# A change to a kernel

A Trainium2 kernel in Tile for eight cores. Each change is traced through the code before it is run; then its result is given, and at the end why.

## The inputs

From the reference program:

~~~python
kernel_name = 'mk_cond_resid_d2_seqx_r4_bbf4a2'
~~~

The reference program's inputs, by name, type and shape, before any split over the cores:

~~~text
x: bfloat16 [4, 512, 256]
cond_8: bfloat16 [4, 8]
L0_cond_weight: bfloat16 [8, 256, 256]
L0_cond_mask: bfloat16 [256, 256]
L0_cond_bias: bfloat16 [256]
L1_cond_skill_gate: bfloat16 [8, 256, 1024]
L1_cond_skill_up: bfloat16 [8, 256, 1024]
L1_cond_skill_down: bfloat16 [8, 1024, 256]
L1_cond_shared_gate: bfloat16 [256, 1024]
L1_cond_shared_up: bfloat16 [256, 1024]
L1_cond_shared_down: bfloat16 [1024, 256]
~~~

## The kernel

This version passes the check below.

~~~python
import concourse.bass as bass
import concourse.tile as tile
from concourse import mybir, masks
from concourse.kernels.custom_comms.operand import get_peer_info
from concourse.libnrt import PhysicalAddress
BF = mybir.dt.bfloat16
F32 = mybir.dt.float32
ACTF = mybir.ActivationFunctionType
ALU = mybir.AluOpType
AX = mybir.AxisListType
ET = mybir.EngineType
def input_shard_spec():
    return {
        "x": (("core_a", "core_b"), "hbm", None),
        "L0_cond_weight": (None, ("core_a", "core_b", "hbm"), None),
        "L0_cond_mask": (("core_a", "core_b", "hbm"), None),
    }
def _rank0(arm):
    base = arm.pa.phys - arm.pa.phys % 8
    want = arm.logical - arm.logical % 8
    for k in range(8):
        pa = PhysicalAddress.from_phys(base + k, node_id=arm.pa.node_id)
        if pa.to_logical() == want:
            return pa
    raise AssertionError("no rank 0 on this chip")
def kernel(tc, ins, outs):
    nc = tc.nc
    x = ins["x"][0]
    cond = ins["cond_8"]
    W = ins["L0_cond_weight"]
    mask = ins["L0_cond_mask"]
    bias = ins["L0_cond_bias"]
    sg, su, sd = ins["L1_cond_skill_gate"], ins["L1_cond_skill_up"], ins["L1_cond_skill_down"]
    hg, hu, hd = ins["L1_cond_shared_gate"], ins["L1_cond_shared_up"], ins["L1_cond_shared_down"]
    out = outs[0]
    with (
        tc.sbuf_pool(name="sb", bufs=1) as sb,
        tc.psum_pool(name="ps", bufs=1) as ps,
    ):
        W_sb = sb.tile([128, 2, 256], BF, name="W_sb")
        mask_sb = sb.tile([128, 256], BF, name="mask_sb")
        call = sb.tile([128, 4, 8], BF, name="call")
        x_sb = sb.tile([128, 2, 256], BF, name="x_sb")
        bias_sb = sb.tile([128, 2], BF, name="bias_sb")
        wt = []
        COLS = [[(0, 256), (256, 256), (512, 512)]] + 2 * [[(0, 512), (512, 512)]]
        for n in range(3):
            cols = COLS[n]
            g = [sb.tile([128, 2, w], BF, name=f"wg{n}_{c}") for c, w in cols]
            u = [sb.tile([128, 2, w], BF, name=f"wu{n}_{c}") for c, w in cols]
            d = sb.tile([128, 8, 256], BF, name=f"wd{n}")
            wt.append((g, u, d))
        wT_send = [sb.tile([128, 8, 32], BF, name=f"wT_send{k}") for k in range(2)]
        wT_all = [sb.tile([128, 8, 32], BF, name=f"wT_all{k}") for k in range(2)]
        PIECES = [(0, 0, 256), (1, 0, 192), (1, 192, 64)]
        mine = [sb.tile([128, 256], BF, name=f"mine{j}") for j in range(2)]
        every = [sb.tile([128, 7, 256], BF, name=f"every{j}") for j in range(2)]
        with tc.collective(
            replica_groups=[list(range(8))], shared_outs=[t[:] for t in (*wT_all, *every)], sems=5
        ) as cc, tc.manual_schedule(engines={ET.PE, ET.DVE, ET.Activation, ET.SP, ET.Pool}):
            nc.sync.dma_start(
                out=call[:].rearrange("p b g -> p (b g)"),
                in_=cond.rearrange("b g -> (b g)").unsqueeze(0).to_broadcast([128, 32]),
            )
            zz = sb.tile([128, 512], BF, name="zz")
            nc.vector.memset(zz[:], 0.0)
            nc.vector.memset(mask_sb[:], 0.0)
            nc.sync.dma_start(out=W_sb[:], in_=W.rearrange("(gh gl) o t -> (gl o) gh t", gl=4))
            nc.sync.dma_start(out=mask_sb[0:32, :], in_=mask[:, :])
            nc.sync.dma_start(out=x_sb[:], in_=x.rearrange("(j p) h -> p j h", j=2))
            warm = sb.tile([128, 1], BF, name="warm")
            nc.scalar.activation(out=warm[:], in_=zz[:, 0:1], func=ACTF.Gelu_apprx_tanh)
            def load_gu(n, M, which, b, eng=nc.sync):
                c, w = COLS[n][b]
                return eng.dma_start(
                    out=wt[n][which][b][:], in_=M.rearrange("(p k) i -> p k i", k=2)[:, :, c : c + w]
                )
            def load_d(n, D, eng=nc.sync):
                return eng.dma_start(out=wt[n][2][:], in_=D.rearrange("(k p) h -> p k h", p=128))
            load_gu(0, hg, 0, 0)
            load_gu(0, hu, 1, 0)
            load_gu(0, hg, 0, 1)
            load_gu(0, hu, 1, 1)
            with nc.allow_non_contiguous_dma(reason="256 elements"):
                nc.sync.dma_start(out=bias_sb[:], in_=bias.rearrange("(p k) -> p k", k=2))
            ident = sb.tile([128, 128], BF, name="ident")
            masks.make_identity(nc, ident[:])
            vpid = nc.vector.partition_id()
            dm = sb.tile([128, 32], BF, name="dm")
            sel = sb.tile([128, 4], BF, name="sel")
            with nc.allow_low_precision(reason="sums of one 1 and 0s"):
                nc.vector.tensor_reduce(
                    out=sel[:], in_=ident[:].rearrange("p (a o) -> p a o", a=4), axis=AX.X, op=ALU.add
                )
                nc.vector.tensor_reduce(
                    out=dm[:], in_=ident[:].rearrange("p (a o) -> p o a", a=4), axis=AX.X, op=ALU.add
                )
            pz = ps.tile([128, 512], F32, name="pA")
            def dummy(n, w=512):
                for _ in range(n):
                    nc.tensor.matmul(pz[:, 0:w], lhsT=zz[:, 0:128], rhs=zz[:, 0:w], start=True, stop=True)
            dummy(4)
            dummy(2, 256)
            ysel = sb.tile([128, 8, 4], BF, name="ysel")
            nc.vector.tensor_mul(
                out=ysel[:], in0=call[:].rearrange("p b (h l) -> p (b h) l", l=4),
                in1=sel[:].unsqueeze(1).to_broadcast([128, 8, 4]),
            )
            yb = sb.tile([128, 4, 2], BF, name="yb")
            with nc.allow_low_precision(reason="sum of one bf16 and 0s"):
                nc.vector.tensor_reduce(out=yb[:], in_=ysel[:], axis=AX.X, op=ALU.add)
            R = [sb.tile([128, 4, 32], BF, name=f"R{gh}") for gh in range(2)]
            for gh in range(2):
                nc.vector.tensor_mul(
                    out=R[gh][:],
                    in0=dm[:].unsqueeze(1).to_broadcast([128, 4, 32]),
                    in1=yb[:, :, gh].unsqueeze(2).to_broadcast([128, 4, 32]),
                )
            pW = [ps.tile([128, 4, 16, 2], F32, name="pg", bufs=2) for k in range(2)]
            pM = [ps.tile([128, 16, 2], F32, name=f"po{1 + k}") for k in range(2)]
            mT = [sb.tile([128, 32], BF, name=f"mT{k}") for k in range(2)]
            cs = [slice(128 * tt, 128 * tt + 128) for tt in range(2)]
            for k in range(2):
                for tt in range(2):
                    nc.tensor.matmul(
                        pM[k][:, :, tt], lhsT=mask_sb[:, cs[tt]],
                        rhs=ident[:, 0:32].rearrange("p (m k) -> p k m", k=2)[:, k], start=True, stop=True,
                    )
                nc.scalar.copy(out=mT[k][:], in_=pM[k][:].rearrange("p m t -> p (m t)"))
            for k in range(2):
                for tt in range(2):
                    for gh in range(2):
                        nc.tensor.matmul(
                            pW[k][:, :, :, tt], lhsT=W_sb[:, gh, cs[tt]],
                            rhs=R[gh][:].rearrange("p b (m k) -> p k b m", k=2)[:, k],
                            start=(gh == 0), stop=(gh == 1),
                        )
                ev = nc.vector.tensor_mul(
                    out=wT_send[k][:].rearrange("p (b q) o -> p b q o", q=2),
                    in0=pW[k][:].rearrange("p b m t -> p b (m t)").unsqueeze(2).to_broadcast([128, 4, 2, 32]),
                    in1=mT[k][:].unsqueeze(1).unsqueeze(1).to_broadcast([128, 4, 2, 32]),
                )
                inc = cc.remote_dma_broadcast_einops(
                    wT_all[k][:], wT_send[k][:], remote_sem=cc.sems[3 + k], rearrange="R p S f -> S p R f"
                )
                if k == 0:
                    evacuated = ev
            held = load_gu(0, hg, 0, 2)
            tc.add_manual_dep(
                held.ins, evacuated.ins.name,
                mybir.DependencyInfo(mybir.DependencyClass.Sync, mybir.DependencyReason.DATA),
                reason="the exchange goes first on the DMA engines",
            )
            load_gu(0, hu, 1, 2)
            xT = [sb.tile([128, 2, 128], BF, name=f"xT{j}") for j in range(2)]
            for j in range(2):
                pT = ps.tile([128, 2, 128], F32, name="pu", bufs=2)
                for tt in range(2):
                    nc.tensor.matmul(
                        pT[:, tt], lhsT=x_sb[:, j, 128 * tt : 128 * tt + 128], rhs=ident[:], start=True, stop=True
                    )
                if j == 0:
                    nc.scalar.copy(out=xT[j][:], in_=pT[:])
                else:
                    nc.vector.tensor_copy(out=xT[j][:], in_=pT[:])
            dummy(1)
            po = [ps.tile([128, w], F32, name=f"po{i}") for i, (_, _, w) in enumerate(PIECES)]
            cf = sb.tile([128, 8], F32, name="cf")
            nc.vector.tensor_copy(out=cf[:], in_=call[:, bass.ds(vpid // 2, 1), :].rearrange("p b g -> p (b g)"))
            mx = sb.tile([128, 8], F32, name="mx")
            ix = sb.tile([128, 8], mybir.dt.uint32, name="ix")
            nc.vector.max(out=mx[:], in_=cf[:])
            nc.vector.max_index(out=ix[:], in_max=mx[:], in_values=cf[:])
            dl = sb.tile([128, 1], F32, name="dl")
            nc.vector.tensor_sub(out=dl[:], in0=mx[:, 0:1], in1=mx[:, 1:2])
            e1 = nc.sync.value_load(ix[0:1, 0:1], min_val=0, max_val=7)
            e2 = nc.sync.value_load(ix[0:1, 1:2], min_val=0, max_val=7)
            G = [hg] + [sg[bass.ds(e, 1)].rearrange("o h i -> (o h) i") for e in (e1, e2)]
            U = [hu] + [su[bass.ds(e, 1)].rearrange("o h i -> (o h) i") for e in (e1, e2)]
            D = [hd] + [sd[bass.ds(e, 1)].rearrange("o h i -> (o h) i") for e in (e1, e2)]
            for n in (1, 2):
                for c in range(2):
                    load_gu(n, G[n], 0, c)
                    load_gu(n, U[n], 1, c)
                if n == 1:
                    load_d(0, D[0])
            load_d(1, D[1])
            load_d(2, D[2])
            bias_f = sb.tile([128, 2], F32, name="bias_f")
            nc.vector.tensor_copy(out=bias_f[:], in_=bias_sb[:])
            bias_bc = sb.tile([128, 256], BF, name="bias_bc")
            nc.sync.dma_start(out=bias_bc[:], in_=bias.rearrange("(a h) -> a h", a=1).to_broadcast([128, 256]))
            xb = sb.tile([128, 2, 256], F32, name="xb")
            nc.gpsimd.tensor_add(out=xb[:], in0=x_sb[:], in1=bias_bc[:].unsqueeze(1).to_broadcast([128, 2, 256]))
            px = [[ps.tile([128, 128], F32, name=nm, bufs=2) for nm in ("pg", "pu")] for k in range(2)]
            toks = [slice(128 * j, 128 * j + 128) for j in range(2)]
            for j in range(2):
                for k in range(2):
                    nc.tensor.matmul(
                        px[k][j][:], lhsT=x_sb[:, j].rearrange("p (m k) -> p k m", k=2)[:, k], rhs=ident[:],
                        start=True, stop=False,
                    )
            x1T = [sb.tile([128, 256], BF, name=f"x1T{k}") for k in range(2)]
            wv = [t[:].rearrange("p r (m t) -> p t (r m)", t=2) for t in wT_all]
            for k in range(2):
                cc.wait_inc(cc.sems[3 + k], inc, acquire=[wT_all[k][:]])
                for j in (1, 0):
                    for tt in range(2):
                        nc.tensor.matmul(
                            px[k][j][:], lhsT=wv[k][:, tt], rhs=xT[j][:, tt], start=False, stop=(tt == 1)
                        )
                nc.scalar.activation(
                    out=x1T[k][:, toks[1]], in_=px[k][1][:], func=ACTF.Identity, bias=bias_f[:, k : k + 1]
                )
                nc.vector.tensor_scalar(
                    out=x1T[k][:, toks[0]], in0=px[k][0][:], scalar1=bias_f[:, k : k + 1], scalar2=None, op0=ALU.add
                )
                for i, (j, c0, w) in enumerate(PIECES):
                    for tt in range(2):
                        nc.tensor.matmul(
                            po[i][:].rearrange("p (m k) -> p k m", k=2)[:, k], lhsT=xT[j][:, tt],
                            rhs=wv[k][:, tt, c0 // 2 : (c0 + w) // 2], start=(k == 0 and tt == 0), stop=False,
                        )
            th = sb.tile([128, 1], F32, name="th")
            nc.scalar.activation(out=th[:], in_=dl[:], func=ACTF.Tanh, scale=0.5)
            wsel = [sb.tile([128, 1], F32, name=f"wsel{i}") for i in range(2)]
            for i, s in enumerate((0.5, -0.5)):
                nc.vector.tensor_scalar(out=wsel[i][:], in0=th[:], scalar1=s, scalar2=0.5, op0=ALU.mult, op1=ALU.add)
            def down(i, n, last=False):
                j, c0, w = PIECES[i]
                for k in range(8):
                    nc.tensor.matmul(
                        po[i][:], lhsT=acts[n][k // 2][:, k % 2, 128 * j : 128 * j + 128],
                        rhs=wt[n][2][:, k, c0 : c0 + w], start=False, stop=(last and k == 7),
                    )
            def evac(i):
                j, c0, w = PIECES[i]
                nc.vector.tensor_add(out=mine[j][:, c0 : c0 + w], in0=po[i][:], in1=xb[:, j, c0 : c0 + w])
            def gate_up(n, ip, which, dst, ks):
                b = max(b for b, (c, w) in enumerate(COLS[n]) if c <= 256 * ip)
                for k2 in range(2):
                    c0 = 256 * ip + 128 * k2 - COLS[n][b][0]
                    for k in ks:
                        nc.tensor.matmul(
                            dst[:, k2], lhsT=wt[n][which][b][:, k, c0 : c0 + 128], rhs=x1T[k][:],
                            start=(k == 0 and (k2 == 0 or len(ks) == 2)),
                            stop=(k == 1 and (k2 == 1 or len(ks) == 2)),
                        )
            acts = []
            for n in range(3):
                acts.append([])
                for ip in range(4):
                    pg, pu = [ps.tile([128, 2, 256], F32, name=nm, bufs=2) for nm in ("pg", "pu")]
                    if n == 0 and ip == 0:
                        for k in range(2):
                            gate_up(n, ip, 0, pg, (k,))
                            gate_up(n, ip, 1, pu, (k,))
                    else:
                        gate_up(n, ip, 0, pg, (0, 1))
                        gate_up(n, ip, 1, pu, (0, 1))
                    h = sb.tile([128, 2, 256], BF, name="h", bufs=3)
                    nc.scalar.activation(out=h[:], in_=pg[:], func=ACTF.Gelu_apprx_tanh)
                    a = sb.tile([128, 2, 256], BF, name=f"a{n}{ip}")
                    if n == 0:
                        nc.vector.tensor_mul(out=a[:], in0=h[:], in1=pu[:])
                    else:
                        nc.vector.scalar_tensor_tensor(
                            out=a[:], in0=h[:], scalar=wsel[n - 1][:, 0:1], in1=pu[:], op0=ALU.mult, op1=ALU.mult
                        )
                    acts[n].append(a)
                if n:
                    down(0, n - 1)
            down(0, 2, last=True)
            evac(0)
            for i in (1, 2):
                for n in range(3):
                    down(i, n, last=(n == 2))
                evac(i)
            rows = out.rearrange("b (q j p) h -> j p (b q) h", q=2, j=2)
            for arm in tc.SwitchCoreId([ET.Pool, ET.SP], n=128):
                rank = arm.logical % 8
                if rank == 0:
                    base = arm.pa.phys - arm.pa.phys % 8
                    n_in = [0, 0]
                    for k in range(8):
                        pa = PhysicalAddress.from_phys(base + k, node_id=arm.pa.node_id)
                        r = pa.to_logical() % 8
                        if r:
                            n_in[r // 4] += get_peer_info(pa, arm.pa).peer_dma_mask.bit_count()
                    cc.wait_entry_barrier(synchronizes=[e[:] for e in every])
                    nc.sync.dma_start(out=rows[0][:, 0], in_=mine[0][:])
                    cc.wait_inc(cc.sems[0], sum(n_in), acquire=[every[0][:]])
                    nc.sync.dma_start(out=rows[0][:, 1:8], in_=every[0][:])
                    nc.sync.dma_start(out=rows[1][:, 0], in_=mine[1][:])
                    for d, part in enumerate((slice(0, 3), slice(3, 7))):
                        cc.wait_inc(cc.sems[1 + d], 2 * n_in[d], acquire=[every[1][:, part]])
                        nc.sync.dma_start(out=rows[1][:, part.start + 1 : part.stop + 1], in_=every[1][:, part])
                else:
                    to = _rank0(arm)
                    peer = get_peer_info(arm.pa, to)
                    for i, (j, c0, w) in enumerate(PIECES):
                        cc.remote_dma(
                            every[j][:, rank - 1, c0 : c0 + w], mine[j][:, c0 : c0 + w],
                            remote_sem=cc.sems[1 + rank // 4 if j else 0],
                            pid=peer.peer_pid, routing_id=peer.peer_routing_id, dma_engine_mask=peer.peer_dma_mask,
                        )
~~~

## The check

Each version is built for the chip and then run in the instruction-level simulator with its race detector on. The run must end, and the outputs must be finite and agree with the reference within bounds. A version can fail by a data race, a semaphore race, a deadlock, NaN or inf, wrong values, a read of memory that it has not written, or a refusal by the build. The simulator fills memory that was never written with NaN and refuses most reads of bytes that still belong to an earlier tile. Tile gives a tile its slot at its first write; tiles of one tag take their slots in the order in which the code first writes them, while other ready work may be reordered; a deadlock over slots is found when the kernel is built.

## Change 1, to the kernel above

~~~diff
--- before.py
+++ after.py
@@ -43,11 +43,12 @@
         x_sb = sb.tile([128, 2, 256], BF, name="x_sb")
         bias_sb = sb.tile([128, 2], BF, name="bias_sb")
         wt = []
-        COLS = [[(0, 256), (256, 256), (512, 512)]] + 2 * [[(0, 512), (512, 512)]]
+        COLS = (0, 512)
         for n in range(3):
-            cols = COLS[n]
-            g = [sb.tile([128, 2, w], BF, name=f"wg{n}_{c}") for c, w in cols]
-            u = [sb.tile([128, 2, w], BF, name=f"wu{n}_{c}") for c, w in cols]
+            g = [sb.tile([128, 2, 512], BF, name=f"wg{n}_{c}") for c in COLS]
+            u = [sb.tile([128, 2, 512], BF, name=f"wu{n}_{c}") for c in COLS]
+            if n == 0:
+                g[0], u[0] = [[sb.tile([128, 512], BF, name=f"w{a}0_0{k}") for k in range(2)] for a in "gu"]
             d = sb.tile([128, 8, 256], BF, name=f"wd{n}")
             wt.append((g, u, d))
         wT_send = [sb.tile([128, 8, 32], BF, name=f"wT_send{k}") for k in range(2)]
@@ -71,18 +72,19 @@
             warm = sb.tile([128, 1], BF, name="warm")
             nc.scalar.activation(out=warm[:], in_=zz[:, 0:1], func=ACTF.Gelu_apprx_tanh)
             def load_gu(n, M, which, b, eng=nc.sync):
-                c, w = COLS[n][b]
-                return eng.dma_start(
-                    out=wt[n][which][b][:], in_=M.rearrange("(p k) i -> p k i", k=2)[:, :, c : c + w]
-                )
+                src = M.rearrange("(p k) i -> p k i", k=2)[:, :, COLS[b] : COLS[b] + 512]
+                return eng.dma_start(out=wt[n][which][b][:], in_=src)
             def load_d(n, D, eng=nc.sync):
                 return eng.dma_start(out=wt[n][2][:], in_=D.rearrange("(k p) h -> p k h", p=128))
-            load_gu(0, hg, 0, 0)
-            load_gu(0, hu, 1, 0)
-            load_gu(0, hg, 0, 1)
-            load_gu(0, hu, 1, 1)
+            def load_half(M, which, k):
+                src = M.rearrange("(p k) i -> p k i", k=2)[:, k, 0:512]
+                nc.sync.dma_start(out=wt[0][which][0][k][:], in_=src)
+            load_half(hg, 0, 0)
+            load_half(hu, 1, 0)
             with nc.allow_non_contiguous_dma(reason="256 elements"):
                 nc.sync.dma_start(out=bias_sb[:], in_=bias.rearrange("(p k) -> p k", k=2))
+            load_half(hg, 0, 1)
+            load_half(hu, 1, 1)
             ident = sb.tile([128, 128], BF, name="ident")
             masks.make_identity(nc, ident[:])
             vpid = nc.vector.partition_id()
@@ -128,12 +130,12 @@
                     )
                 nc.scalar.copy(out=mT[k][:], in_=pM[k][:].rearrange("p m t -> p (m t)"))
             for k in range(2):
-                for tt in range(2):
-                    for gh in range(2):
+                for gh in range(2):
+                    for tt in range(2):
                         nc.tensor.matmul(
                             pW[k][:, :, :, tt], lhsT=W_sb[:, gh, cs[tt]],
                             rhs=R[gh][:].rearrange("p b (m k) -> p k b m", k=2)[:, k],
-                            start=(gh == 0), stop=(gh == 1),
+                            start=(gh == 0 and tt == 0), stop=(gh == 1 and tt == 1),
                         )
                 ev = nc.vector.tensor_mul(
                     out=wT_send[k][:].rearrange("p (b q) o -> p b q o", q=2),
@@ -145,13 +147,13 @@
                 )
                 if k == 0:
                     evacuated = ev
-            held = load_gu(0, hg, 0, 2)
+            held = load_gu(0, hg, 0, 1)
             tc.add_manual_dep(
                 held.ins, evacuated.ins.name,
                 mybir.DependencyInfo(mybir.DependencyClass.Sync, mybir.DependencyReason.DATA),
                 reason="the exchange goes first on the DMA engines",
             )
-            load_gu(0, hu, 1, 2)
+            load_gu(0, hu, 1, 1)
             xT = [sb.tile([128, 2, 128], BF, name=f"xT{j}") for j in range(2)]
             for j in range(2):
                 pT = ps.tile([128, 2, 128], F32, name="pu", bufs=2)
@@ -237,12 +239,12 @@
                 j, c0, w = PIECES[i]
                 nc.vector.tensor_add(out=mine[j][:, c0 : c0 + w], in0=po[i][:], in1=xb[:, j, c0 : c0 + w])
             def gate_up(n, ip, which, dst, ks):
-                b = max(b for b, (c, w) in enumerate(COLS[n]) if c <= 256 * ip)
+                w = wt[n][which][ip // 2]
                 for k2 in range(2):
-                    c0 = 256 * ip + 128 * k2 - COLS[n][b][0]
+                    c0 = 256 * (ip % 2) + 128 * k2
                     for k in ks:
                         nc.tensor.matmul(
-                            dst[:, k2], lhsT=wt[n][which][b][:, k, c0 : c0 + 128], rhs=x1T[k][:],
+                            dst[:, k2], lhsT=w[k][:, c0 : c0 + 128] if isinstance(w, list) else w[:, k, c0 : c0 + 128], rhs=x1T[k][:],
                             start=(k == 0 and (k2 == 0 or len(ks) == 2)),
                             stop=(k == 1 and (k2 == 1 or len(ks) == 2)),
                         )
~~~

### Trace

1. The diff in order.
 - `COLS` becomes `(0, 512)`. All gate and up tiles are `[128, 2, 512]`. For n == 0, `g[0]` and `u[0]` are replaced by lists of two `[128, 512]` tiles, names `wg0_00`, `wg0_01`, `wu0_00`, `wu0_01`.
 - `load_gu` slices 512 columns from `COLS[b]`. `load_half` loads one k of the first 512 columns. Four half loads replace four 256-column loads, with the bias load between the pairs.
 - The `pW` matmuls swap the tt and gh loops, with `start` only on the first of four and `stop` only on the last.
 - `held` and its partner use block 1 instead of block 2.
 - `gate_up` picks block `ip // 2`, and column `256 * (ip % 2) + 128 * k2`.

2. Tiles and names. The comprehension over "gu" returns two lists, assigned to `g[0]` and `u[0]` before `wt.append((g, u, d))`, so `wt[0][0][0]` is the list [wg0_00, wg0_01]. Do names collide? The plain tiles are `wg0_0`, `wg0_512`, `wu0_0`, `wu0_512`, all distinct from the four new names. The original `wg0_0` and `wu0_0` objects lose their references: nothing writes or reads them. A tile takes its slot at its first write, so they take none. Even if space were reserved, that is 2 x 2048 bytes per partition. Weights are about 36 KiB in all, far from the limit. No read can reach the unwritten pair, since `gate_up` and the loads go through `wt`.

3. Half loads. `M.rearrange("(p k) i -> p k i", k=2)[:, k, 0:512]` has shape [128, 512], and so does the destination. Partition p of `wg0_00` receives row 2p and of `wg0_01` row 2p+1, columns 0..511. The last dimension is contiguous, 1024-byte runs, on the SP queue with no cast. The calls are (hg,0,0), (hu,1,0), (hg,0,1), (hu,1,1): all four new tiles are written. The bias load keeps its `allow_non_contiguous_dma` block and still writes `bias_sb` before `bias_f` is made from it.

4. Remaining loads. For n = 0, block 1: `wt[0][0][1]` is `wg0_512`, source columns 512..1023, shape [128, 2, 512]. The up side is the same with `wu0_512`. For n = 1 and 2, c = 0 and 1 give columns 0..511 and 512..1023 into plain tiles. Is `load_gu` ever called with n = 0 and b = 0, where `[:]` on a list would give a list? The calls for n = 0 use b = 1 only. Is block 2 still named anywhere? Both former uses now pass 1. `held` is still the return value of `dma_start`, so `held.ins` exists.

5. The manual edge. `held` on SP waits for the DVE multiply of k = 0. That multiply needs `pW[0]`, `mT[0]` and R. Those rest on `W_sb`, `mask_sb` and `call`, all loaded on SP ahead of `held`, and on compute work that precedes. The four half loads also precede `held` and carry no wait on compute of their own, as they are the first writes of their tiles. There is no cycle back into SP.

6. The accumulation in `pW`. Each `pW[k]` is 4 x 16 x 2 fp32 = 512 bytes per partition, within one bank. For k = 0 the sequence is:
 - gh 0, tt 0: start, writes the even columns
 - gh 0, tt 1: no start, writes the odd columns
 - gh 1, tt 0: no start, even columns
 - gh 1, tt 1: stop, odd columns
 
 Does the second matmul add onto stale data, given that the "pg" banks or an earlier kernel may have left data? The Trainium skill's PSUM page says a `first_mm` matmul clears the written bits of the whole 2 KiB bank over the quadrants written, and that a strided output sets bits only on its own columns. The output has M = 128, so all four quadrants are cleared. The odd columns therefore have clear bits, and the second matmul overwrites and sets them. The third and fourth add gh 1 to their own columns. Each column holds gh0 + gh1, in the same order as before.

7. Could the clear in step 6 destroy something live? With the old flags, tt = 1 would open a second group after tt = 0 was finished. With the new loop two groups are interleaved, and a start on tt = 1 would have erased the bits of tt = 0. The condition `gh == 0 and tt == 0` prevents exactly that: one start per bank. For k = 1 the other "pg" buffer is used, another bank, so its start does not touch `pW[0]` while DVE reads it. `stop` has no hardware effect by the same page, and DVE reads after all four writes through Tile's dependency on the tile.

8. Operands in that loop. `lhsT=W_sb[:, gh, cs[tt]]` is [128, 128], and `R[gh]` with k picked is [128, 4, 16], 64 columns, matching `pW[k][:, :, :, tt]`. The indices remain bound correctly after the swap.

9. `gate_up` by hand. n = 0, ip = 0: w is the list, c0 = 0 and 128, and `w[k][:, c0:c0+128]` is rows 2p+k, matching `x1T[k]`, whose partition p holds h = 2p+k. ip = 1: c0 = 256 and 384, ending at 512, inside the half. ip = 2: `wt[0][which][1]` is a plain tile, columns 0..255 = global 512..767. ip = 3: 256..511 = global 768..1023. n = 2, ip = 3: the same. Does the local `w` clash with another? It is local to `gate_up`; `down` and `evac` unpack their own w.

10. PSUM flags for n = 0, ip = 0 with `ks=(k,)`: start only at k = 0, k2 = 0; k2 = 1 overwrites on cleared bits; k = 1 adds. `pg` and `pu` are different banks, so the interleave is harmless. Tags stay pA, pg x2, pu x2, po0, po1, po2 = 8 banks, and the order of first writes is unchanged.

11. Exchange and output code, semaphores 0..4 and the waits are untouched. No removed line carried a wait apart from load completions, which Tile regenerates per tile.

12. Weighing. The riskiest new access is the `tt = 1` matmul with start false in `pW`. It is closed by `start=(gh == 0 and tt == 0)` clearing the whole bank first. A residual doubt is whether the builder objects to two tiles that are created and never used, which the printed lines do not indicate. The forecast is that the version runs and agrees with the reference.

Verdict before the run: it passes the check (chance of passing: 91 in 100).

### Result

The version passed the check.

## Why change 1 passed

A near version was refused by the build:

~~~text
ValueError: I-144: neuron-cc cannot compile the DMA traced at kernel.py:89. Its destination access pattern on wg0_0_105 is [[256, 2], [512, 128], [1, 256]] ([step, count] in elements, after Bass reshaped it to match the other side), starting at element 0. Dim 0 has a step of 256, but dim 0 on SB visits partitions, which are 512 elements apart in this tensor. To stay inside one partition, make that partition dim 0 with a count of 1 and put the steps in later dims, for example tile[p : p + 1, :].rearrange("o (a b) -> o a b", b=...). To visit several partitions, step a multiple of 512 elements, or issue one DMA for each step of dim 0.
~~~

From that version to this one (the hunks that bear on the fault; 2 others are left out):

~~~diff
--- before.py
+++ after.py
@@ -44,9 +44,10 @@
         bias_sb = sb.tile([128, 2], BF, name="bias_sb")
         wt = []
-        COLS = [[(0, 256), (256, 256), (512, 512)]] + 2 * [[(0, 512), (512, 512)]]
+        COLS = (0, 512)
         for n in range(3):
-            cols = COLS[n]
-            g = [sb.tile([128, 2, w], BF, name=f"wg{n}_{c}") for c, w in cols]
-            u = [sb.tile([128, 2, w], BF, name=f"wu{n}_{c}") for c, w in cols]
+            g = [sb.tile([128, 2, 512], BF, name=f"wg{n}_{c}") for c in COLS]
+            u = [sb.tile([128, 2, 512], BF, name=f"wu{n}_{c}") for c in COLS]
+            if n == 0:
+                g[0], u[0] = [[sb.tile([128, 512], BF, name=f"w{a}0_0{k}") for k in range(2)] for a in "gu"]
             d = sb.tile([128, 8, 256], BF, name=f"wd{n}")
             wt.append((g, u, d))
@@ -72,17 +73,17 @@
             nc.scalar.activation(out=warm[:], in_=zz[:, 0:1], func=ACTF.Gelu_apprx_tanh)
             def load_gu(n, M, which, b, eng=nc.sync):
-                c, w = COLS[n][b]
-                return eng.dma_start(
-                    out=wt[n][which][b][:].rearrange("p k i -> k p i"),
-                    in_=M.rearrange("(p k) i -> k p i", k=2)[:, :, c : c + w],
-                )
+                src = M.rearrange("(p k) i -> p k i", k=2)[:, :, COLS[b] : COLS[b] + 512]
+                return eng.dma_start(out=wt[n][which][b][:], in_=src)
             def load_d(n, D, eng=nc.sync):
                 return eng.dma_start(out=wt[n][2][:], in_=D.rearrange("(k p) h -> p k h", p=128))
-            load_gu(0, hg, 0, 0)
-            load_gu(0, hu, 1, 0)
+            def load_half(M, which, k):
+                src = M.rearrange("(p k) i -> p k i", k=2)[:, k, 0:512]
+                nc.sync.dma_start(out=wt[0][which][0][k][:], in_=src)
+            load_half(hg, 0, 0)
+            load_half(hu, 1, 0)
             with nc.allow_non_contiguous_dma(reason="256 elements"):
                 nc.sync.dma_start(out=bias_sb[:], in_=bias.rearrange("(p k) -> p k", k=2))
-            load_gu(0, hg, 0, 1)
-            load_gu(0, hu, 1, 1)
+            load_half(hg, 0, 1)
+            load_half(hu, 1, 1)
             ident = sb.tile([128, 128], BF, name="ident")
             masks.make_identity(nc, ident[:])
@@ -239,10 +240,10 @@
                 nc.vector.tensor_add(out=mine[j][:, c0 : c0 + w], in0=po[i][:], in1=xb[:, j, c0 : c0 + w])
             def gate_up(n, ip, which, dst, ks):
-                b = max(b for b, (c, w) in enumerate(COLS[n]) if c <= 256 * ip)
+                w = wt[n][which][ip // 2]
                 for k2 in range(2):
-                    c0 = 256 * ip + 128 * k2 - COLS[n][b][0]
+                    c0 = 256 * (ip % 2) + 128 * k2
                     for k in ks:
                         nc.tensor.matmul(
-                            dst[:, k2], lhsT=wt[n][which][b][:, k, c0 : c0 + 128], rhs=x1T[k][:],
+                            dst[:, k2], lhsT=w[k][:, c0 : c0 + 128] if isinstance(w, list) else w[:, k, c0 : c0 + 128], rhs=x1T[k][:],
                             start=(k == 0 and (k2 == 0 or len(ks) == 2)),
                             stop=(k == 1 and (k2 == 1 or len(ks) == 2)),
~~~

The easiest place to break was the load of the gate and up weights, where the two k rows are to be separated. The near version put k outermost inside each DMA of `load_gu`: `out=wt[n][which][b][:].rearrange("p k i -> k p i")`. That puts k in dim 0 of an SBUF operand. On a `[128, 2, 256]` tile the pattern is `[[256, 2], [512, 128], [1, 256]]`, and the build refused it because dim 0 steps 256 elements while partitions lie 512 apart. The message states this rule, and the SBUF skill page says the same of engine operands: partitions come from dim 0 alone.

Here each k has its own tile and DMA. `src = M.rearrange("(p k) i -> p k i", k=2)[:, k, 0:512]` into `wt[0][which][0][k][:]` leaves p in dim 0 on both sides, so dim 0 of the destination steps one row of 512 elements. `load_gu` likewise writes `wt[n][which][b][:]` unpermuted. `w[k][:, c0 : c0 + 128] if isinstance(w, list)` reads the halves back, row 2p+k against `x1T[k]`.

The `pW` reordering is held by `start=(gh == 0 and tt == 0)`: one clear of the bank, then overwrite on the odd columns and accumulation after. The printed hunks of the near diff show no change there, and the near version was refused by the build and never ran, so it does not test that line.

On a chip. No chip run of this version is shown, and a pass in the simulator leaves that open.

The trace in hindsight. The forecast was right. Step 3 decided the part that the near version tests: p leads on both sides of each half load. Step 6 decided the `pW` flags.
The figure in step 2, "Weights are about 36 KiB in all", holds for the tiles that are used: per partition, three pairs of gate and up are 3 x 2 x 2 x 1024 x 2 = 24 KiB and the three down tiles 3 x 4 KiB = 12 KiB, which is 36 KiB; the two unused tiles, which the step counts separately as 2 x 2048 bytes, would add 4 KiB if reserved, giving 40.
The pass settles the doubt in step 12 about two tiles created and never used.

To carry over. When a change splits or reorders a DMA by an inner index such as k, check that dim 0 of the SBUF side still steps whole partitions. When it also interleaves matmul groups in one PSUM bank and the same quadrants, check that only the first matmul there has `start`.
